# A change to a kernel

A Trainium2 kernel in raw Bass. Each change is traced through the code before it is run; then its result is given, and at the end why.

## The inputs

From the reference program:

~~~python
kernel_name = 'mk_prb_d2_jaxref_r8_1d309a'
~~~

The reference program's inputs, by name, type and shape:

~~~text
L0_attn_x: float32 [4, 512, 128]
L0_attn_gamma: float32 [128]
L0_attn_w_qkv: float32 [128, 3072]
L0_attn_temperature: float32 [16, 1, 1]
L0_attn_w_out: float32 [1024, 128]
L0_ffn_gate_w: float32 [64, 128]
L0_ffn_gate_bias: float32 [64]
L0_ffn_Wg: float32 [64, 88, 128]
L0_ffn_Wu: float32 [64, 88, 128]
L0_ffn_Wd: float32 [64, 128, 88]
L0_ffn_Sg: float32 [176, 128]
L0_ffn_Su: float32 [176, 128]
L0_ffn_Sd: float32 [128, 176]
L1_attn_enc_q: float32 [8, 128, 16]
L1_attn_enc_v: float32 [8, 128, 16]
L1_attn_metric_w1: float32 [128, 64]
L1_attn_metric_b1: float32 [64]
L1_attn_metric_w2: float32 [64, 128]
L1_attn_metric_b2: float32 [128]
L1_attn_base_metric: float32 [8, 16]
L1_attn_hebb_U: float32 [8, 16, 4]
L1_attn_hebb_V: float32 [8, 4, 16]
L1_attn_decoder: float32 [128, 128]
L1_ffn_fast_b: float32 [16, 16]
L1_ffn_w_fc: float32 [512, 128]
L1_ffn_w_proj: float32 [128, 512]
L1_ffn_u: float32 [512, 16]
L1_ffn_v: float32 [16, 128]
L1_ffn_gate: float32 []
~~~

## The kernel

This version passes the check below. Parts that the changes do not touch are left out, as marked.

~~~python
import numpy as np
import concourse.bass as bass
from concourse import mybir
from contextlib import ExitStack
F = mybir.dt.float32
FR = mybir.dt.float32r
BF = mybir.dt.bfloat16
ALU = mybir.AluOpType
ACT = mybir.ActivationFunctionType
AX = mybir.AxisListType.X
B, T, C = 4, 512, 128
NT = T // 128
HQ, DH = 16, 64
NE, NI = 64, 88
NF = 46
NR = 44
NH, HD = 8, 16
WIN, KTOP = 64, 32
PADK = WIN - 1
TQ = 16
WK = PADK + TQ
GT = 4
NG = T // (TQ * GT)
FAR = float(2.0 ** 59)
MAGIC = 12582912.0
TAKEN = -1.0
OUTSIDE = -1.0e30
SEL = 11
LAG = 3
# ... lines 30 to 41 stand in the diff
def constants():
    c = np.zeros((128, NCONST), np.float32)
    p = np.arange(128)
    def put(name, v):
        a, w = CONST[name]
        c[:v.shape[0], a:a + w] = v
# ... lines 48 to 50 left out
    put("tri", np.repeat(((j < i) * 1.0).reshape(1, 64), 128, 0))
    put("neglo", (p[:, None] % 32 >= 16) * -1.0)
    put("ones", np.ones((128, 128)))
    t = np.arange(TQ)
    put("e16", (t[:, None] == p[None, :] % TQ) * 1.0)
# ... lines 56 to 62 stand in the diff
    s = np.zeros((128, SEL, 128), np.float32)
    f = np.arange(SEL * 128).reshape(SEL, 128)
    for a in range(4):
        for e in range(16):
            hit = (f // NI == e) * 1.0
# ... lines 68 to 70 left out
def program(nc, d, out):
    ctx = ExitStack()
    with ctx:
        def sb(name, shape, dt=F):
            return ctx.enter_context(nc.sbuf_tensor(name, shape, dt))
# ... lines 76 to 80 left out
        queue = {k: [] for k in ("pe", "dve", "act", "pool", "sp")}
# ... lines 82 to 85 left out
        def put(eng, fn, waits, signal):
            need = []
            for name, value in waits:
                if seen[eng].get(name, 0) < value:
                    seen[eng][name] = value
                    need.append((name, value))
            queue[eng].append((need, fn, signal))
        def engine(eng):
            def emit(fn, *waits, signal=True):
                if not signal:
                    put(eng, fn, waits, None)
                    return None
                count[eng] += 1
                put(eng, fn, waits, (eng, 1))
                return eng, count[eng]
            return emit
        PE, DVE, SC, PO = engine("pe"), engine("dve"), engine("act"), engine("pool")
        loads = {}
        def DMA(name, dst, src, *waits):
            sem(name)
            loads[name] = loads.get(name, 0) + 16
            put("sp", lambda e: e.dma_start(dst, src), waits, (name, 16))
            return name, loads[name]
        def mm(dst, lhsT, rhs, *waits, start=True, stop=True, signal=False, loose=False):
            return PE(lambda e: e.matmul(dst, lhsT, rhs, start=start, stop=stop, skip_group_check=loose),
                      *waits, signal=signal)
        def tr(dst, src, ident, *waits, signal=False):
            return PE(lambda e: e.transpose(dst, src, ident), *waits, signal=signal)
        def tt(emit, dst, a, b, op, *waits):
            return emit(lambda e: e.tensor_tensor(dst, a, b, op), *waits)
        def ts(emit, dst, a, s1, s2, op0, op1, *waits):
            if op1 is None:
                return emit(lambda e: e.tensor_scalar(dst, a, s1, None, op0), *waits)
            return emit(lambda e: e.tensor_scalar(dst, a, s1, s2, op0, op1), *waits)
        def stt(dst, a, s, b, op0, op1, *waits, acc=None):
            return DVE(lambda e: e.scalar_tensor_tensor(dst, a, s, b, op0, op1, accum_out=acc), *waits)
        def act(dst, src, f, *waits, bias=0.0, scale=1.0, acc=None):
            return SC(lambda e: e.activation(dst, src, f, bias=bias, scale=scale, accum_out=acc), *waits)
        def copy(emit, dst, src, *waits):
            return emit(lambda e: e.tensor_copy(dst, src), *waits)
        def rcp(dst, src, *waits):
            return DVE(lambda e: e.reciprocal(dst, src), *waits)
        class Bank:
            def __init__(self, name):
                self.t = ctx.enter_context(nc.psum_tensor(name, [128, 512], F))
                self.free = []
        bG0, bG1, bU0, bU1, bR, bA, X0, X1 = [Bank(f"bank{i}") for i in range(8)]
        bG, bU = [bG0, bG1], [bU0, bU1]
        cst = sb("cst", [128, NCONST])
        def K(name, rows=128):
            a, w = CONST[name]
            return cst[0:rows, a:a + w]
        ident = K("ident")
        bd = K("bd")
        sel = sb("sel", [128, SEL * 128], FR)
        e16 = sb("e16", [TQ, 128], BF)
        band = sb("band", [TQ, WK], BF)
# ... lines 143 to 146 left out
        wqk = sb("wqk", [128, 2 * HQ * DH])
        wvT = sb("wvT", [128, 8, 128])
        wout = sb("wout", [128, 8, 128])
        gateT = sb("gateT", [128, NE])
        gbias = sb("gbias", [128, NE])
        tsc = sb("tsc", [128, 8])
        gs = sb("gs", [128, 1])
        encq = sb("encq", [128, 128])
        encv = sb("encv", [128, 128])
        w1 = sb("w1", [128, 64])
        b1 = sb("b1", [64, 1])
        w2 = sb("w2", [64, 128])
        mb = sb("mb", [128, 3])
        hbu = sb("hbu", [32, 2, 128])
        HB = sb("HB", [128, 128])
        dec = sb("dec", [128, 128])
        fbT = sb("fbT", [16, 16])
        vv = sb("vv", [16, 128])
        uT = sb("uT", [16, 512])
        gt = sb("gt", [16, 1])
        lr = sb("lr", [16, 128])
        WfT = sb("WfT", [128, 512])
        WpT = sb("WpT", [128, 4, 128])
        bsc = sb("bsc", [128, 2, 8])
        xs = sb("xs", [128, B * NT, 128])
        xHs = [sb(f"xH{i}", [128, T], FR) for i in range(2)]
        xLs = [sb(f"xL{i}", [128, T], FR) for i in range(2)]
        RW = [sb(f"RW{i}", [128, T], FR) for i in range(2)]
        xTs = [sb(f"xT{i}", [128, T]) for i in range(2)]
        HT = sb("HT", [128, T], FR)
        S = [sb(f"S{i}", [128, T]) for i in range(RING)]
        st = sb("st", [128, NT, 6])
        mv = sb("mv", [128, NT, 2])
        lnvs = [sb(f"lnv{i}", [128, 5, NT]) for i in range(2)]
        xn = sb("xn", [128, NT, 128])
        Gss = [sb(f"Gs{i}", [128, 128]) for i in range(2)]
        PR = sb("PR", [128, 1024])
        GWk = sb("GWk", [128, 1024])
        rk = sb("rk", [128, 512])
        rq = sb("rq", [128, 6, 8])
        z = sb("z", [128, 512])
        Rm = PR
        Ms = sb("Ms", [128, 128])
        sc = sb("sc", [128, NT * NE])
        sfc = sb("sfc", [128, NT * NE])
        wk8 = sb("wk8", [128, NT * NE])
        t1 = GWk
        m8r = sb("m8r", [128, NT, 8])
        rsum = sb("rsum", [128, 2, NT])
        rw2 = sb("rw2", [128, NT, 128])
# ... lines 197 to 203 stand in the diff
        kp = sb("kp", [128, PADK + T])
        ksq = sb("ksq", [128, PADK + T])
        mk2 = sb("mk2", [128, PADK + T])
        met = sb("met", [128, 16])
        hb = sb("hb", [64, 1])
        nmbd = sb("nmbd", [128, 128])
        nm79 = sb("nm79", [128, WK])
        hf = sb("hf", [128, T])
        hg = sb("hg", [128, T])
# ... lines 213 to 219 stand in the diff
        sm = [sb(f"sm{i}", [128, 3, GT]) for i in range(2)]
        wT = [sb(f"wT{i}", [128, GT * 128]) for i in range(2)]
        vw = [sb(f"vw{i}", [WK, GT, 128]) for i in range(2)]
        vd = nc.dram_tensor("vscratch", [B, PADK + T, 128], F, kind="Internal").ap()
        def flat(t):
            return t[:, :, :].rearrange("p a b -> p (a b)")
        lx = {}
# ... lines 227 to 230 left out
        l_c = DMA("ld_c", cst[:, :], d["consts"])
        DMA("ld_g", gateT[:, :], d["gateT"])
        l_g = DMA("ld_g", gbias[:, :], d["gbias"].to_broadcast([128, NE]))
        lw, at = [], 0
        def load_w(n):
            at = sum(CHUNKS[:n])
# ... lines 237 to 287 left out
        def setup1():
            def ternary(w3, scale, n, pieces, *waits):
                a = DVE(lambda e: e.tensor_reduce(scale[:, 0:pieces], w3, AX, ALU.add,
                                                  apply_absolute_value=True), *waits)
# ... lines 292 to 294 left out
                tmp = z[:, :].rearrange("p (a c) -> p a c", c=n1)
# ... lines 296 to 303 left out
                return r
            z_free = list(free["z"])
            a = ternary(rr[0][:, :].rearrange("p (a c) -> p a c", a=4), bsc[:, 0, :], 128, 4, l_b)
            z_free.append(a)
            yield
# ... lines 309 to 329 stand in the diff
            X0.free = [c2]
# ... lines 331 to 351 stand in the diff
            return n
        def route(b):
# ... lines 354 to 378 stand in the diff
                p = mm(X0.t[:, 0:128], xn[:, i, :], xn[:, i, :], l, *X0.free, start=(i == 0), stop=(i == NT - 1),
                       signal=(i == NT - 1))
            free["xn"] = [p]
            s3 = sfc[:, :].rearrange("p (i e) -> p i e", i=NT)
            a = tt(DVE, s3, sc[:, :].rearrange("p (i e) -> p i e", i=NT),
# ... lines 384 to 389 left out
            def tmp(k, w):
                at = 256 * k if k < 2 else 384 + 64 * k
# ... lines 392 to 433 left out
            free["sc"] = [m]
            for i in range(NT):
                w = wk8[:, NE * i:NE * i + NE].rearrange("p (a e) -> p a e", e=16)
                for k in range(2):
                    m = ts(DVE, rw2[:, i, :].rearrange("p (a k e) -> p a k e", k=2, e=16)[:, :, k, :], w,
# ... lines 439 to 468 stand in the diff
                p = mm(X0.t[:, k:k + 1], PR[:, 128 * k:128 * k + 128], K("ones")[:, 0:1], a, *X0.free,
                       signal=(k == 7))
# ... lines 471 to 490 stand in the diff
                s, k = h % 2, h // 2
                p = mm(X0.t[64 * s:64 * s + 64, DH * k:DH * k + DH], wqk[:, DH * h:DH * h + DH],
                       GWk[:, DH * h:DH * h + DH], c, *X0.free, signal=(h == HQ - 1))
            free["GWk"] = [p]
            z3 = z[:, :].rearrange("p (a e) -> p a e", e=DH)
# ... lines 496 to 536 stand in the diff
                        ALU.mult, ALU.add, p)
            X0.free = [a]
            attended[b] = a
            yield
        def experts():
# ... lines 542 to 548 left out
            def project(bank, n, at):
                b, w = n // NF, n % WRING
                hi, lo = Whi[w][:, at:at + 128], Wlo[w][:, at:at + 128]
                xH, xL = xHs[b % 2], xLs[b % 2]
# ... lines 553 to 557 left out
            for n in range(total + LAG):
# ... lines 559 to 577 left out
                if 0 <= m < total and m % NF < NR:
                    b1, i = m // NF, m % NF
# ... lines 580 to 589 left out
                if m >= 0:
                    i = m % NF
                    p = mm(bA.t[:, :], WdT[:, i, :], S[m % RING][:, :], t_h[m], *(bA.free if i == 0 else []),
                           start=(i == 0), stop=(i == NF - 1), signal=True)
                    free["S"][m % RING] = [p]
                    if i == NF - 1:
                        c = act(mo[:, :], bA.t[:, :], ACT.Copy, p, *free["mo"])
# ... lines 597 to 731 stand in the diff
                yield
            chosen = {}
            def choose(g):
                s = g % 2
                ed = Ed[(g // 2) % 2][:, GT * s:GT * s + GT, :]
                wk, w8, sums = Wk[s], m8[s], sm[s]
                lv = DMA(f"ld_v{s}", vw[s][:, :, :], vd_window(b, g * GT * TQ), vs, *free["vw"][s])
                last = [near[g // 2], *free["Wk"][s]]
                for r in range(KTOP // 8):
                    src = ed if r == 0 else wk
                    for i in range(GT):
                        a = DVE(lambda q, i=i, src=src, w8=w8: q.max(w8[:, i, :], src[:, i, :]), *last)
                    for i in range(GT):
                        c = DVE(lambda q, i=i, src=src, wk=wk, w8=w8: q.match_replace(
                            wk[:, i, :], w8[:, i, :], src[:, i, :], TAKEN), a)
                    last = [c]
                    yield
                for i in range(GT):
                    a = stt(wk[:, i, :], wk[:, i, :], TAKEN, ed[:, i, :], ALU.is_equal, ALU.mult, c,
                            acc=sums[:, 0, i:i + 1])
                if s == 1:
                    free["Ed"][(g // 2) % 2] = [a]
                c = ts(DVE, sums[:, 1, :], sums[:, 0, :], 1e-8, None, ALU.add, None, a)
                c = rcp(sums[:, 2, :], sums[:, 1, :], c)
                for i in range(GT):
                    c2 = ts(PO, wk[:, i, :], wk[:, i, :], sums[:, 2, i:i + 1], 1.0, ALU.mult, ALU.mult, c)
# ... lines 758 to 781 stand in the diff
                a = tt(PO, cT[:, t0:t0 + GT * TQ].rearrange("p (a t) -> p a t", a=GT), w4[:, :, 0, :], w4[:, :, 1, :],
                       ALU.add, a, hq, *free["cT"])
                free["wT"][s] = [a]
                lastc[:] = [a]
# ... lines 786 to 793 stand in the diff
            while work or live:
                live += work.pop(tick, [])
                live = [q for q in live if next(q, 0) is None]
                tick += 1
                yield
            free["mk2"] = lastp
            free["ksq"] = lastp
            a = tt(DVE, cT[:, :], cT[:, :], hf[:, :], ALU.add, *lastc)
            free["hf"] = [a]
            a = tt(DVE, cT[:, :], cT[:, :], kp[:, PADK:], ALU.mult, a)
# ... lines 804 to 815 stand in the diff
            live = list(gens)
            while live:
                live = [q for q in live if next(q, 0) is None]
                yield
        def vd_window(b, t0):
            rows = vd[b, t0:t0 + WK, :]
# ... lines 822 to 864 stand in the diff
                for s, v in waits:
                    eng.wait_ge(sems[s], v)
                ins = fn(eng)
                if signal is not None:
                    ins.then_inc(sems[signal[0]], signal[1])
        block = ctx.enter_context(nc.Block())
        @block.sync
        def _(eng):
# ... lines 873 to 877 left out
        def _(eng):
            run(eng, "pe")
        @block.vector
        def _(eng):
            run(eng, "dve")
        @block.scalar
        def _(eng):
# ... lines 885 to 943 left out
~~~

## The check

Each version is built for the chip and then run in the instruction-level simulator with its race detector on. The run must end, and the outputs must be finite and agree with the reference within bounds. A version can fail by a data race, a semaphore race, a deadlock, NaN or inf, wrong values, a read of memory that it has not written, or a refusal by the build. The simulator fills memory that was never written with NaN and refuses most reads of bytes that still belong to an earlier tile. The race detector takes semaphore waits and drains, with what follows from them, as order. Queue order serves between TensorE's matmuls and transposes, except in the row-tile case below; on another engine it does not order a compute instruction's write after an earlier compute instruction's read, whatever the distance. It also counts as data races, when nothing orders them, two engines on one PSUM bank and 32-partition quadrant, reads included; two matmuls from different row tiles of one tiling mode into one bank and quadrant; and two Pool instructions in which different Q7 cores both read or both write the same 16 partitions, the cores being counted from each operand's start partition. A wait on an engine's compute instruction covers its earlier compute instructions. Most reads of SBUF or PSUM bytes last written under another tensor's name are refused, padding included.

## Change 1, to the kernel above

~~~diff
--- before.py
+++ after.py
@@ -30,12 +30,14 @@
 RING = 5
 WRING = 3
 CHUNKS = [2, 4, 8, 16, 16]
-STEPS = [45, 130, 130, 115]
+STEPS = [60, 60, 60, 50]
+WINDOW_STEPS = 85
+POINTS = 4 * NF - 8
 counted = []
 CONST = {}
 _at = 0
 for _n, _w in (("ident", 128), ("bd", 128), ("tri", 64), ("neglo", 1), ("ones", 128), ("e16", 128),
-               ("band", WK), ("eps5", 1), ("eps8", 1)):
+               ("band", WK), ("eps8", 1)):
     CONST[_n] = (_at, _w)
     _at += _w
 NCONST = _at
@@ -56,7 +58,6 @@
     k = np.arange(WK)
     inside = (k[None] >= t[:, None]) & (k[None] <= t[:, None] + PADK)
     put("band", np.where(k[None] == t[:, None] + PADK, FAR, np.where(inside, 0.0, -FAR)))
-    put("eps5", np.full((128, 1), 1e-5))
     put("eps8", np.full((128, 1), 1e-8))
     return c
 def selectors():
@@ -197,7 +198,7 @@
         mo = sb("mo", [128, T])
         st1 = sb("st1", [128, NT, 6])
         mv1 = sb("mv1", [128, NT, 2])
-        ln1 = sb("ln1", [128, 5, NT])
+        ln1 = sb("ln1", [128, 3, NT])
         yn = mo[:, :].rearrange("p (a c) -> p a c", a=NT)
         vt = yn
         yT = sb("yT", [128, T])
@@ -213,7 +214,7 @@
         cT = hg
         rr = [sb(f"rr{i}", [128, T]) for i in range(2)]
         Qb = [r[:, :].rearrange("p (a c) -> p a c", a=GT) for r in rr]
-        Qs = sb("Qs", [128, GT, 128])
+        Qs = [sb(f"Qs{i}", [128, GT, 128]) for i in range(2)]
         Ed = [sb(f"Ed{i}", [128, 2 * GT, WK]) for i in range(2)]
         Wk = [sb(f"Wk{i}", [128, GT, WK]) for i in range(2)]
         m8 = [sb(f"m8{i}", [128, GT, 8]) for i in range(2)]
@@ -309,21 +310,21 @@
             p = mm(X0.t[0:16, 0:128], fbT[:, :], vv[:, :], l_b, *X0.free, signal=True)
             c = ts(DVE, lr[:, :], X0.t[0:16, 0:128], gt[:, 0:1], None, ALU.mult, None, p)
             for k in range(4):
-                mm(X1.t[:, 128 * k:128 * k + 128], rr[0][:, 128 * k:128 * k + 128], ident, a, *X1.free,
+                mm(X0.t[:, 128 * k:128 * k + 128], rr[0][:, 128 * k:128 * k + 128], ident, a, c, *X0.free,
                    start=True, stop=False)
-                p = mm(X1.t[:, 128 * k:128 * k + 128], lr[:, :], uT[:, 128 * k:128 * k + 128], c,
+                p = mm(X0.t[:, 128 * k:128 * k + 128], lr[:, :], uT[:, 128 * k:128 * k + 128], c,
                        start=False, stop=True, signal=(k == 3))
-            c = act(WfT[:, :], X1.t[:, :], ACT.Copy, p)
-            X1.free = [c]
+            c = act(WfT[:, :], X0.t[:, :], ACT.Copy, p)
+            X0.free = [c]
             free["rr"][0] = [p]
             yield
             a = ternary(rr[1][:, :].rearrange("p (a c) -> p a c", a=1), bsc[:, 1, :], 512, 1, l_b)
             free["z"] = [a]
             for k in range(4):
-                p = tr(X1.t[:, 128 * k:128 * k + 128], rr[1][:, 128 * k:128 * k + 128], ident, a, *X1.free,
+                p = tr(X0.t[:, 128 * k:128 * k + 128], rr[1][:, 128 * k:128 * k + 128], ident, a, *X0.free,
                        signal=(k == 3))
-            c = act(WpT[:, :, :], X1.t[:, :].rearrange("p (a c) -> p a c", a=4), ACT.Copy, p)
-            X1.free = [c]
+            c = act(WpT[:, :, :], X0.t[:, :].rearrange("p (a c) -> p a c", a=4), ACT.Copy, p)
+            X0.free = [c]
             free["rr"][1] = [p]
             p = mm(X0.t[:, 0:128], hbu[:, 0, :], hbu[:, 1, :], c, *X0.free, signal=True)
             c2 = act(HB[:, :], X0.t[:, 0:128], ACT.Copy, p)
@@ -331,21 +332,21 @@
             t = stt(mb[:, 2:3], mb[:, 0:1], 0.1, mb[:, 1:2], ALU.mult, ALU.add, l_b)
             ready["second"] = [c2, t]
             yield
-        def layernorm(x, stats, agg, s, y, waits, extra, root):
-            for i in range(NT):
-                a = DVE(lambda e, i=i: e.bn_stats(stats[:, i, :], x[:, i, :]), *waits)
-            for i in range(NT):
-                a2 = DVE(lambda e, i=i: e.bn_aggr(agg[:, i, :], stats[:, i, :]), a)
-            yield
-            if root:
-                act(s[:, 0, :], agg[:, :, 1], ACT.Sqrt, a2, l_c, bias=K("eps5"))
-                r = act(s[:, 2, :], agg[:, :, 1], ACT.Sqrt, scale=float(C))
-                yield
-                q = rcp(s[:, 1, :], s[:, 0, :], r)
-            else:
-                r = act(s[:, 0, :], agg[:, :, 1], ACT.Ln, a2, l_c, bias=K("eps5"))
-                q = act(s[:, 1, :], s[:, 0, :], ACT.Exp, r, scale=-0.5)
-                yield
+        def rsqrt(y, v, tmp, *waits):
+            r = act(y, v, ACT.Ln, *waits)
+            r = act(y, y, ACT.Exp, r, scale=-0.5)
+            yield
+            t = stt(tmp, y, -0.5, y, ALU.mult, ALU.mult, r)
+            t = tt(DVE, tmp, tmp, v, ALU.mult, t)
+            return stt(y, tmp, 1.5, y, ALU.add, ALU.mult, t)
+        def layernorm(x, stats, agg, s, y, waits, extra):
+            for i in range(NT):
+                a = DVE(lambda e, i=i: e.bn_stats(stats[:, i, :], x[:, i, :]), l_c, *waits)
+            for i in range(NT):
+                a = DVE(lambda e, i=i: e.bn_aggr(agg[:, i, :], stats[:, i, :]), a)
+            a = ts(DVE, s[:, 0, :], agg[:, :, 1], 1e-5, None, ALU.add, None, a)
+            yield
+            q = yield from rsqrt(s[:, 1, :], s[:, 0, :], s[:, 2, :], a)
             for i in range(NT):
                 n = ts(DVE, y[:, i, :], x[:, i, :], agg[:, i, 0:1], s[:, 1, i:i + 1], ALU.subtract, ALU.mult,
                        q, *extra)
@@ -354,25 +355,27 @@
             x = xs[:, NT * b:NT * b + NT, :]
             xTb, xH, xL, lnv, Gs = xTs[b % 2], xHs[b % 2], xLs[b % 2], lnvs[b % 2], Gss[b % 2]
             RWb = RW[b % 2]
-            n = yield from layernorm(x, st, mv, lnv, xn, [lx[b]], free["xn"], True)
-            a = tt(DVE, lnv[:, 3, :], lnv[:, 2, :], lnv[:, 1, :], ALU.mult, n)
-            a = ts(DVE, lnv[:, 3, :], lnv[:, 3, :], 1e-12, None, ALU.max, None, a)
-            rn = rcp(lnv[:, 4, :], lnv[:, 3, :], a)
-            for i in range(NT):
-                p = tr(X0.t[:, 128 * i:128 * i + 128], xn[:, i, :], ident, n, *X0.free, signal=(i == NT - 1))
-            yield
+            n = yield from layernorm(x, st, mv, lnv, xn, [lx[b]], free["xn"])
+            a = stt(lnv[:, 3, :], mv[:, :, 1], float(C), lnv[:, 1, :], ALU.mult, ALU.mult, n)
+            a = tt(DVE, lnv[:, 3, :], lnv[:, 3, :], lnv[:, 1, :], ALU.mult, a)
+            a = ts(DVE, lnv[:, 3, :], lnv[:, 3, :], 1e-24, None, ALU.max, None, a)
+            for i in range(NT):
+                p = tr(X0.t[:, 128 * i:128 * i + 128], xn[:, i, :], ident, n, l_c, *X0.free, signal=(i == NT - 1))
+            rn = yield from rsqrt(lnv[:, 4, :], lnv[:, 3, :], lnv[:, 2, :], a)
             c = act(xTb[:, :], X0.t[:, :], ACT.Copy, p, *free["xT"][b % 2])
             X0.free = [c]
-            h = act(xH[:, :], xTb[:, :], ACT.Copy, c)
+            h = act(xH[:, :], xTb[:, :], ACT.Copy, c, *free["xH"][b % 2])
             xready[b] = tt(PO, xL[:, :], xTb[:, :], xH[:, :].bitcast(F), ALU.subtract, h)
             for i in range(NT):
-                l = ts(DVE, xn[:, i, :], xn[:, i, :], lnv[:, 4, i:i + 1], None, ALU.mult, None, rn, p)
-            for i in range(NT):
-                p = mm(X1.t[:, NE * i:NE * i + NE], xTb[:, 128 * i:128 * i + 128], gateT[:, :], c, l_g, *X1.free,
+                l = ts(PO, xn[:, i, :], xn[:, i, :], lnv[:, 4, i:i + 1], 1.0, ALU.mult, ALU.mult, rn, p)
+            yield
+            for i in range(NT):
+                p = mm(X0.t[:, NE * i:NE * i + NE], xTb[:, 128 * i:128 * i + 128], gateT[:, :], c, l_g, *X0.free,
                        signal=(i == NT - 1))
             yield
-            e = act(sc[:, :], X1.t[:, 0:NT * NE], ACT.Exp, p, *free["sc"], scale=-1.0)
-            X1.free = [e]
+            e = act(sc[:, :], X0.t[:, 0:NT * NE], ACT.Exp, p, *free["sc"], scale=-1.0)
+            X0.free = [e]
+            yield
             a = ts(DVE, sc[:, :], sc[:, :], 1.0, None, ALU.add, None, e)
             a = rcp(sc[:, :], sc[:, :], a)
             for i in range(NT):
@@ -439,30 +442,31 @@
                            rsum[:, 1, i:i + 1], 2.5, ALU.mult, ALU.mult, a, *free["rw2"])
             yield
             for i in range(NT):
-                p = tr(X1.t[:, 128 * i:128 * i + 128], rw2[:, i, :], ident, m, *X1.free, signal=(i == NT - 1))
+                p = tr(X0.t[:, 128 * i:128 * i + 128], rw2[:, i, :], ident, m, *X0.free, signal=(i == NT - 1))
             free["rw2"] = [p]
             yield
-            h = act(HT[:, :], X1.t[:, :], ACT.Copy, p, *free["HT"])
-            m = stt(RWb[:, :], HT[:, :].bitcast(F), K("neglo"), X1.t[:, :], ALU.mult, ALU.add, h, *free["RW"][b % 2])
-            X1.free = [m]
+            h = act(HT[:, :], X0.t[:, :], ACT.Copy, p, *free["HT"])
+            m = stt(RWb[:, :], HT[:, :].bitcast(F), K("neglo"), X0.t[:, :], ALU.mult, ALU.add, h, *free["RW"][b % 2])
+            X0.free = [m]
             free["HT"] = [m]
             rwready[b] = m
             yield
         def attend(b):
             x = xs[:, NT * b:NT * b + NT, :]
             xTb, lnv, Gs, g = xTs[b % 2], lnvs[b % 2], Gss[b % 2], gready[b]
-            gw = [X0, X1]
             for k in range(2):
                 h = slice(512 * k, 512 * k + 512)
-                p = mm(gw[k].t[:, :], Gs[:, :], wqk[:, h], g, ready["wqk"], *gw[k].free, signal=True)
-                a = tt(DVE, PR[:, h], gw[k].t[:, :], wqk[:, h], ALU.mult, p, *free["PR"])
-                gw[k].free = [a]
+                p = mm(X0.t[:, :], Gs[:, :], wqk[:, h], g, ready["wqk"], *X0.free, signal=True)
+                yield
+                a = tt(DVE, PR[:, h], X0.t[:, :], wqk[:, h], ALU.mult, p, *free["PR"])
+                X0.free = [a]
                 yield
             for k in range(2):
                 h = slice(512 * k, 512 * k + 512)
-                p = mm(gw[k].t[:, :], Gs[:, :], wqk[:, 1024 + 512 * k:1536 + 512 * k], *gw[k].free, signal=True)
-                c = act(GWk[:, h], gw[k].t[:, :], ACT.Copy, p, *free["GWk"])
-                gw[k].free = [c]
+                p = mm(X0.t[:, :], Gs[:, :], wqk[:, 1024 + 512 * k:1536 + 512 * k], *X0.free, signal=True)
+                yield
+                c = act(GWk[:, h], X0.t[:, :], ACT.Copy, p, *free["GWk"])
+                X0.free = [c]
                 yield
             free["Gs"][b % 2] = [p]
             for k in range(8):
@@ -471,20 +475,24 @@
             yield
             r1 = ts(DVE, rq[:, 0, :], X0.t[:, 0:8], 1e-24, None, ALU.max, None, p, *free["rq"])
             X0.free = [r1]
-            a = tt(DVE, PR[:, :], GWk[:, :], wqk[:, 1024:2048], ALU.mult, c, p)
+            a = tt(PO, PR[:, :], GWk[:, :], wqk[:, 1024:2048], ALU.mult, c, p)
+            yield
             v = PR[:, :].rearrange("p (a s e) -> p a s e", s=2, e=DH)
             for s in range(2):
-                p = mm(X1.t[64 * s:64 * s + 64, :].rearrange("p (a e) -> p a e", e=DH), K("ones")[:, 0:64],
-                       v[:, :, s, :], a, *X1.free, signal=(s == 1))
+                p = mm(X0.t[64 * s:64 * s + 64, :].rearrange("p (a e) -> p a e", e=DH), K("ones")[:, 0:64],
+                       v[:, :, s, :], a, *X0.free, signal=(s == 1))
             free["PR"] = [p]
             yield
-            r = ts(DVE, rk[:, :], X1.t[:, :], 1e-24, None, ALU.max, None, p)
-            X1.free = [r]
-            act(rq[:, 1, :], rq[:, 0, :], ACT.Sqrt, r1)
-            r = act(rk[:, :], rk[:, :], ACT.Sqrt, r)
-            yield
-            r1 = rcp(rq[:, 2, :], rq[:, 1, :], r)
-            rkt = rcp(rk[:, :], rk[:, :], r)
+            r = ts(DVE, rk[:, :], X0.t[:, :], 1e-24, None, ALU.max, None, p)
+            X0.free = [r]
+            k0, kt = PR[:, 0:512], PR[:, 512:1024]
+            e = act(k0, rk[:, :], ACT.Ln, r, p)
+            e = act(k0, k0, ACT.Exp, e, scale=-0.5)
+            r1 = yield from rsqrt(rq[:, 2, :], rq[:, 0, :], rq[:, 1, :], r1)
+            a = tt(PO, kt, k0, k0, ALU.mult, e)
+            a = tt(PO, kt, kt, rk[:, :], ALU.mult, a)
+            a = ts(PO, kt, kt, -0.5, 1.5, ALU.mult, ALU.add, a)
+            rkt = tt(PO, rk[:, :], k0, kt, ALU.mult, a)
             rqt = tt(DVE, rq[:, 3, :], rq[:, 2, :], tsc[:, :], ALU.mult, r1, ready["tsc"])
             yield
             for h in range(HQ):
@@ -496,41 +504,44 @@
             def wide(v):
                 return v.unsqueeze(2).to_broadcast([128, 8, DH])
             yield
+            yield
             a = tt(DVE, z[:, :], X0.t[:, :], rk[:, :], ALU.mult, p, rkt, *free["z"])
             X0.free = [a]
-            a = tt(DVE, z3, z3, wide(rq[:, 3, :]), ALU.mult, a, rqt)
+            a = tt(PO, z3, z3, wide(rq[:, 3, :]), ALU.mult, a, rqt)
+            yield
             m = DVE(lambda e: e.tensor_reduce(rq[:, 4, :], z3, AX, ALU.max), a)
-            a = tt(DVE, z3, z3, wide(rq[:, 4, :]), ALU.subtract, m)
+            a = tt(PO, z3, z3, wide(rq[:, 4, :]), ALU.subtract, m)
             yield
             a = act(z[:, :], z[:, :], ACT.Exp, a)
             yield
             m = DVE(lambda e: e.tensor_reduce(rq[:, 5, :], z3, AX, ALU.add), a)
             m = rcp(rq[:, 0, :], rq[:, 5, :], m)
-            a = tt(DVE, z3, z3, wide(rq[:, 0, :]), ALU.mult, m)
+            a = tt(PO, z3, z3, wide(rq[:, 0, :]), ALU.mult, m)
             free["rq"] = [a]
             yield
-            for h in range(HQ):
-                s, k = h % 2, h // 2
-                bank = (X0, X1)[k // 4]
-                p = mm(bank.t[64 * s:64 * s + 64, 128 * (k % 4):128 * (k % 4) + 128],
-                       z3[64 * s:64 * s + 64, k, :], wout[64 * s:64 * s + 64, k, :], a, *bank.free,
-                       signal=(h % 8 == 7))
-                if h % 8 == 7:
-                    c = act(Rm[:, 512 * (k // 4):512 * (k // 4) + 512], bank.t[:, :], ACT.Copy, p, *free["PR"])
-                    bank.free = [c]
-                    yield
+            for k in range(2):
+                for h in range(8 * k, 8 * k + 8):
+                    s, i = h % 2, h // 2
+                    p = mm(X0.t[64 * s:64 * s + 64, 128 * (i % 4):128 * (i % 4) + 128],
+                           z3[64 * s:64 * s + 64, i, :], wout[64 * s:64 * s + 64, i, :], a, *X0.free,
+                           signal=(h % 8 == 7))
+                yield
+                c = act(Rm[:, 512 * k:512 * k + 512], X0.t[:, :], ACT.Copy, p, rkt)
+                X0.free = [c]
+                yield
             free["z"] = [p]
-            yield
             for k in range(8):
-                p = mm(X1.t[:, 0:128], wvT[:, k, :], Rm[:, 128 * k:128 * k + 128], c, *X1.free,
+                p = mm(X0.t[:, 0:128], wvT[:, k, :], Rm[:, 128 * k:128 * k + 128], c, *X0.free,
                        start=(k == 0), stop=(k == 7), signal=(k == 7))
             free["PR"] = [p]
             yield
-            a = ts(DVE, Ms[:, :], X1.t[:, 0:128], gs[:, 0:1], None, ALU.mult, None, p, ready["gs"])
-            X1.free = [a]
+            a = ts(DVE, Ms[:, :], X0.t[:, 0:128], gs[:, 0:1], None, ALU.mult, None, p, ready["gs"])
+            X0.free = [a]
+            yield
             for i in range(NT):
                 p = mm(X0.t[:, 128 * i:128 * i + 128], xTb[:, 128 * i:128 * i + 128], Ms[:, :], a, *X0.free,
                        signal=(i == NT - 1))
+            free["xT"][b % 2] = [p]
             yield
             for i in range(NT):
                 a = stt(x[:, i, :], X0.t[:, 128 * i:128 * i + 128], lnv[:, 4, i:i + 1], x[:, i, :],
@@ -597,135 +608,141 @@
                         bA.free = [c]
                         moready[m // NF] = c
                 yield n
-        def second(b):
+        def dense(b):
+            x = xs[:, NT * b:NT * b + NT, :]
+            while b not in yready:
+                yield
+            for i in range(NT):
+                r = PR[:, 512 * (i % 2):512 * (i % 2) + 512]
+                for k in range(4):
+                    p = mm(X0.t[:, 128 * k:128 * k + 128], WfT[:, 128 * k:128 * k + 128],
+                           yT[:, 128 * i:128 * i + 128], *yready[b], *X0.free, signal=(k == 3))
+                yield
+                a = act(r, X0.t[:, :], ACT.Relu, p, *free["PR"])
+                X0.free = [a]
+                a = tt(PO, r, r, r, ALU.mult, a)
+                yield
+                for k in range(4):
+                    p = mm(X0.t[:, 0:128], r[:, 128 * k:128 * k + 128], WpT[:, k, :], a, *X0.free,
+                           start=(k == 0), stop=(k == 3), signal=(k == 3))
+                free["PR"] = [p]
+                yield
+                a = tt(DVE, x[:, i, :], x[:, i, :], X0.t[:, 0:128], ALU.add, p)
+                X0.free = [a]
+                yield
+            free["yT"].append(p)
+            densed[b] = a
+        def second(b, main, bd_, bg):
             x = xs[:, NT * b:NT * b + NT, :]
             xf = x.rearrange("p a c -> p (a c)")
-            for i in range(NT):
-                p = tr(X0.t[:, 128 * i:128 * i + 128], mo[:, 128 * i:128 * i + 128], ident, moready[b], *X0.free,
+            while b not in moready:
+                yield
+            for i in range(NT):
+                p = tr(main.t[:, 128 * i:128 * i + 128], mo[:, 128 * i:128 * i + 128], ident, moready[b], *main.free,
                        signal=(i == NT - 1))
             yield
-            a = tt(DVE, xf, xf, X0.t[:, :], ALU.add, p, attended[b])
-            X0.free = [a]
-            n = yield from layernorm(x, st1, mv1, ln1, yn, [a], [p], True)
-            for i in range(NT):
-                p = tr(X1.t[:, 128 * i:128 * i + 128], yn[:, i, :], ident, n, *X1.free, signal=(i == NT - 1))
-            yield
-            y = act(yT[:, :], X1.t[:, :], ACT.Copy, p, *free["yT"])
-            X1.free = [y]
-            yield
-            pq = mm(X0.t[:, :], encq[:, :], yT[:, :], y, *ready["second"], *X0.free, signal=True)
-            for i in range(NT):
-                pv = mm(X1.t[:, 128 * i:128 * i + 128], yT[:, 128 * i:128 * i + 128], encv[:, :], *X1.free,
+            a = tt(DVE, xf, xf, main.t[:, :], ALU.add, p, attended[b])
+            main.free = [a]
+            n = yield from layernorm(x, st1, mv1, ln1, yn, [a], [p])
+            yield
+            for i in range(NT):
+                p = tr(main.t[:, 128 * i:128 * i + 128], yn[:, i, :], ident, n, *main.free, signal=(i == NT - 1))
+            yield
+            y = act(yT[:, :], main.t[:, :], ACT.Copy, p, *free["yT"])
+            main.free = [y]
+            yready[b] = [y, n, *ready["second"]]
+            yield
+            pq = mm(main.t[:, :], encq[:, :], yT[:, :], *yready[b], *main.free, signal=True)
+            yield
+            kq = act(kp[:, PADK:], main.t[:, :], ACT.Relu, pq, *free["kp"], acc=met[:, 0:1])
+            main.free = [kq]
+            a = DVE(lambda e: e.tensor_reduce(met[:, 1:2], kp[:, PADK::8], AX, ALU.add), kq)
+            a = ts(DVE, met[:, 2:3], met[:, 0:1], 1.0 / T, None, ALU.mult, None, kq)
+            a = stt(met[:, 3:4], met[:, 1:2], 0.5 / (T // 8), met[:, 2:3], ALU.mult, ALU.add, a)
+            kpad = copy(PO, kp[:, 0:PADK], kp[:, PADK:PADK + 1].to_broadcast([128, PADK]), kq)
+            yield
+            for i in range(NT):
+                pv = mm(main.t[:, 128 * i:128 * i + 128], yT[:, 128 * i:128 * i + 128], encv[:, :], *main.free,
                         signal=(i == NT - 1))
-            yield
-            kq = act(kp[:, PADK:], X0.t[:, :], ACT.Relu, pq, *free["kp"], acc=met[:, 0:1])
-            X0.free = [kq]
-            v = act(vt.rearrange("p a c -> p (a c)"), X1.t[:, :], ACT.Relu, pv)
-            X1.free = [v]
+            free["yT"] = [pv]
+            sq = act(ksq[:, :], kp[:, :], ACT.Square, kpad, *free["ksq"])
+            yield
+            v = act(vt.rearrange("p a c -> p (a c)"), main.t[:, :], ACT.Relu, pv, p)
+            main.free = [v]
             DMA(f"st_v{b}", vd[b, PADK:, :].rearrange("(i p) c -> p i c", p=128), vt[:, :, :], v)
             vs = DMA(f"st_v{b}", vd[b, 0:PADK, :].unsqueeze(0), vt[0:1, 0:1, :].to_broadcast([1, PADK, 128]))
             free["mo"] = [vs]
             yield
-            kpad = copy(DVE, kp[:, 0:PADK], kp[:, PADK:PADK + 1].to_broadcast([128, PADK]), kq)
-            a = DVE(lambda e: e.tensor_reduce(met[:, 1:2], kp[:, PADK::8], AX, ALU.add), kq)
-            a = ts(DVE, met[:, 2:3], met[:, 0:1], 1.0 / T, None, ALU.mult, None, kq)
-            a = stt(met[:, 3:4], met[:, 1:2], 0.5 / (T // 8), met[:, 2:3], ALU.mult, ALU.add, a)
-            sq = act(ksq[:, :], kp[:, :], ACT.Square, kpad, *free["ksq"])
-            yield
-            p = mm(X1.t[0:64, 0:1], w1[:, :], met[:, 3:4], a, *X1.free, signal=True)
-            yield
-            h = act(hb[:, :], X1.t[0:64, 0:1], ACT.Gelu, p, bias=b1[:, 0:1])
-            yield
-            p = mm(X1.t[:, 8:9], w2[:, :], hb[:, :], h, signal=True)
-            a = stt(met[:, 4:5], X1.t[:, 8:9], 0.1, mb[:, 2:3], ALU.mult, ALU.add, p)
-            X1.free = [a]
+            p = mm(main.t[0:64, 0:1], w1[:, :], met[:, 3:4], a, *main.free, signal=True)
+            yield
+            h = act(hb[:, :], main.t[0:64, 0:1], ACT.Gelu, p, bias=b1[:, 0:1])
+            yield
+            p = mm(main.t[:, 8:9], w2[:, :], hb[:, :], h, signal=True)
+            yield
+            a = stt(met[:, 4:5], main.t[:, 8:9], 0.1, mb[:, 2:3], ALU.mult, ALU.add, p)
+            main.free = [a]
             a = stt(met[:, 5:6], met[:, 4:5], -1.0, met[:, 4:5], ALU.mult, ALU.min, a)
-            tok = {}
-            def softplus(a):
-                e = act(met[:, 6:7], met[:, 5:6], ACT.Exp, a)
-                yield
-                a = ts(DVE, met[:, 7:8], met[:, 6:7], 1.0, None, ALU.add, None, e)
-                e = act(met[:, 8:9], met[:, 7:8], ACT.Ln, a)
-                a = ts(DVE, met[:, 9:10], met[:, 7:8], -1.0, None, ALU.add, None, a)
-                f0 = ts(DVE, met[:, 10:11], met[:, 9:10], 0.0, None, ALU.is_equal, None, a)
-                a = tt(DVE, met[:, 9:10], met[:, 9:10], met[:, 10:11], ALU.add, f0)
-                a = rcp(met[:, 11:12], met[:, 9:10], a)
-                yield
-                f1 = tt(DVE, met[:, 12:13], met[:, 8:9], met[:, 10:11], ALU.add, e, a)
-                f1 = tt(DVE, met[:, 12:13], met[:, 12:13], met[:, 6:7], ALU.mult, f1)
-                a = tt(DVE, met[:, 13:14], met[:, 12:13], met[:, 11:12], ALU.mult, f1)
-                a = stt(met[:, 14:15], met[:, 4:5], 0.0, met[:, 13:14], ALU.max, ALU.add, a)
-                a = ts(DVE, met[:, 15:16], met[:, 14:15], -1.0, None, ALU.mult, None, a)
-                yield
-                tok["m2"] = ts(DVE, mk2[:, :], kp[:, :], met[:, 14:15], 2.0, ALU.mult, ALU.mult, a, kpad,
-                               *free["mk2"])
-                ts(DVE, nmbd[:, :], bd, met[:, 15:16], None, ALU.mult, None)
-                tok["nb"] = ts(DVE, nm79[:, :], K("ones")[:, 0:WK], met[:, 15:16], None, ALU.mult, None)
-                yield
-            def dense():
-                for k in range(4):
-                    w = rr[k % 2]
-                    p = mm(X0.t[:, :], WfT[:, 128 * k:128 * k + 128], yT[:, :], *X0.free, signal=True)
-                    yield
-                    r = act(w[:, :], X0.t[:, :], ACT.Relu, p, *free["rr"][k % 2])
-                    X0.free = [r]
-                    r = tt(PO, w[:, :], w[:, :], w[:, :], ALU.mult, r)
-                    yield
-                    for i in range(NT):
-                        p = mm(X1.t[:, 128 * i:128 * i + 128], w[:, 128 * i:128 * i + 128], WpT[:, k, :], r,
-                               *(X1.free if k == 0 else []), start=(k == 0 and i == 0), stop=(k == 3), loose=True,
-                               signal=(i == NT - 1))
-                    free["rr"][k % 2] = [p]
-                    yield
-                free["yT"] = [p]
-                a = tt(DVE, xf, xf, X1.t[:, :], ALU.add, p)
-                X1.free = [a]
-                tok["dense"] = a
-                p = mm(X0.t[:, :], bd, ksq[:, PADK:], sq, *X0.free, signal=True)
-                yield
-                g = ts(DVE, hg[:, :], X0.t[:, :], float(np.float32(0.2)) ** 2, 0.1, ALU.is_gt, ALU.mult, p, *free["hg"])
-                a = ts(DVE, hf[:, :], X0.t[:, :], 1e-12, None, ALU.max, None, *free["hf"])
-                X0.free = [a]
-                a = act(hf[:, :], hf[:, :], ACT.Ln, a)
-                a = act(hf[:, :], hf[:, :], ACT.Exp, a, scale=-0.5)
-                p = mm(X1.t[:, :], HB[:, :], kp[:, PADK:], *X1.free, signal=True)
-                yield
-                a = tt(DVE, hg[:, :], hg[:, :], hf[:, :], ALU.mult, a, g)
-                tok["hq"] = tt(DVE, hf[:, :], hg[:, :], X1.t[:, :], ALU.mult, p, a)
-                X1.free = [tok["hq"]]
-                yield
-            for _ in together(softplus(a), dense()):
-                yield
-            m2, nb, hq = tok["m2"], tok["nb"], tok["hq"]
+            p = mm(main.t[:, :], bd, ksq[:, PADK:], sq, *main.free, signal=True)
+            yield
+            g = ts(DVE, hg[:, :], main.t[:, :], float(np.float32(0.2)) ** 2, 0.1, ALU.is_gt, ALU.mult, p, *free["hg"])
+            h = ts(DVE, hf[:, :], main.t[:, :], 1e-24, None, ALU.max, None, *free["hf"])
+            main.free = [h]
+            e = act(met[:, 6:7], met[:, 5:6], ACT.Exp, a)
+            h = act(hf[:, :], hf[:, :], ACT.Ln, h)
+            h = act(hf[:, :], hf[:, :], ACT.Exp, h, scale=-0.5)
+            a = ts(DVE, met[:, 7:8], met[:, 6:7], 1.0, None, ALU.add, None, e)
+            e = act(met[:, 8:9], met[:, 7:8], ACT.Ln, a)
+            p = mm(main.t[:, :], HB[:, :], kp[:, PADK:], *main.free, signal=True)
+            a = ts(DVE, met[:, 9:10], met[:, 7:8], -1.0, None, ALU.add, None, a)
+            f0 = ts(DVE, met[:, 10:11], met[:, 9:10], 0.0, None, ALU.is_equal, None, a)
+            a = tt(DVE, met[:, 9:10], met[:, 9:10], met[:, 10:11], ALU.add, f0)
+            a = rcp(met[:, 11:12], met[:, 9:10], a)
+            yield
+            f1 = tt(DVE, met[:, 12:13], met[:, 8:9], met[:, 10:11], ALU.add, e, a)
+            f1 = tt(DVE, met[:, 12:13], met[:, 12:13], met[:, 6:7], ALU.mult, f1)
+            a = tt(DVE, met[:, 13:14], met[:, 12:13], met[:, 11:12], ALU.mult, f1)
+            a = stt(met[:, 14:15], met[:, 4:5], 0.0, met[:, 13:14], ALU.max, ALU.add, a)
+            a = ts(DVE, met[:, 15:16], met[:, 14:15], -1.0, None, ALU.mult, None, a)
+            m2 = ts(DVE, mk2[:, :], kp[:, :], met[:, 14:15], 2.0, ALU.mult, ALU.mult, a, kpad, *free["mk2"])
+            ts(DVE, nmbd[:, :], bd, met[:, 15:16], None, ALU.mult, None)
+            nb = ts(DVE, nm79[:, :], K("ones")[:, 0:WK], met[:, 15:16], None, ALU.mult, None)
+            a = tt(DVE, hg[:, :], hg[:, :], hf[:, :], ALU.mult, h, g)
+            hq = tt(DVE, hf[:, :], hg[:, :], main.t[:, :], ALU.mult, p, a)
+            main.free = [hq]
             bd4 = bd.rearrange("p (h t) -> p h t", h=NH).unsqueeze(1).to_broadcast([128, GT, NH, TQ])
             near = {}
             lastp, lastc = [], [hq]
             def distances(pair):
                 ed = Ed[pair % 2]
+                ef = flat(ed)
+                a, a2 = [None, None], [None, None]
                 for k in range(2):
                     t0 = (2 * pair + k) * GT * TQ
-                    qb = Qb[k]
-                    a = tt(PO, qb.rearrange("p a (h t) -> p a h t", h=NH),
-                           kp[:, PADK + t0:PADK + t0 + GT * TQ].rearrange("p (a t) -> p a t", a=GT).unsqueeze(2)
-                           .to_broadcast([128, GT, NH, TQ]), bd4, ALU.mult, kq, *free["rr"][k])
+                    a[k] = tt(PO, Qb[k].rearrange("p a (h t) -> p a h t", h=NH),
+                              kp[:, PADK + t0:PADK + t0 + GT * TQ].rearrange("p (a t) -> p a t", a=GT).unsqueeze(2)
+                              .to_broadcast([128, GT, NH, TQ]), bd4, ALU.mult, kq, *free["rr"][k])
                     yield
-                    a2 = act(Qs[:, :, :], qb, ACT.Square, a, *free["Qs"])
+                for k in range(2):
+                    a2[k] = act(Qs[k][:, :, :], Qb[k], ACT.Square, a[k], *free["Qs"][k])
                     yield
+                yield
+                for k in range(2):
+                    t0 = (2 * pair + k) * GT * TQ
+                    bank = bd_[k]
                     for i in range(GT):
-                        o = X0.t[:, WK * i:WK * i + WK]
+                        o = bank.t[:, WK * i:WK * i + WK]
                         w = slice(t0 + TQ * i, t0 + TQ * i + WK)
-                        mm(o, qb[:, i, :], mk2[:, w], a, m2, *X0.free, start=True, stop=False)
+                        mm(o, Qb[k][:, i, :], mk2[:, w], a[k], m2, *bank.free, start=True, stop=False)
                         mm(o, nmbd[:, :], ksq[:, w], nb, sq, start=False, stop=False)
-                        mm(o, Qs[:, i, :], nm79[:, :], a2, start=False, stop=False)
+                        mm(o, Qs[k][:, i, :], nm79[:, :], a2[k], start=False, stop=False)
                         p = mm(o, e16[:, :], band[:, :], ready["band"], start=False, stop=True, signal=(i == GT - 1))
                     free["rr"][k] = [p]
-                    free["Qs"] = [p]
+                    free["Qs"][k] = [p]
                     yield
-                    e = act(flat(ed)[:, GT * WK * k:GT * WK * (k + 1)], X0.t[:, 0:GT * WK], ACT.Relu, p,
+                    e = act(ef[:, GT * WK * k:GT * WK * (k + 1)], bank.t[:, 0:GT * WK], ACT.Relu, p,
                             *free["Ed"][pair % 2], scale=-1.0)
-                    X0.free = [e]
+                    bank.free = [e]
                 lastp[:] = [p]
-                ef = flat(ed)
                 e = act(ef, ef, ACT.Ln, e, bias=K("eps8"))
                 e = act(ef, ef, ACT.Exp, e, scale=0.5)
                 near[pair] = act(ef, ef, ACT.Exp, e, scale=-1.0)
@@ -758,24 +775,24 @@
                 chosen[g] = c2, lv
                 yield
             def gather(g):
-                s, t0 = g % 2, g * GT * TQ
+                s, t0, bank = g % 2, g * GT * TQ, bg[g % 2]
                 wk = Wk[s]
                 c2, lv = chosen[g]
                 for i in range(GT):
-                    p = tr(X1.t[0:WK, 128 * i:128 * i + 128], wk[:, i, :], ident, c2, *X1.free, signal=(i == GT - 1))
+                    p = tr(bank.t[0:WK, 128 * i:128 * i + 128], wk[:, i, :], ident, c2, *bank.free, signal=(i == GT - 1))
                 free["Wk"][s] = [p]
                 yield
-                c = act(wT[s][0:WK, :], X1.t[0:WK, :], ACT.Copy, p, *free["wT"][s])
+                c = act(wT[s][0:WK, :], bank.t[0:WK, :], ACT.Copy, p, *free["wT"][s])
                 yield
                 for i in range(GT):
-                    p = mm(X1.t[:, 128 * i:128 * i + 128], vw[s][:, i, :], wT[s][0:WK, 128 * i:128 * i + 128], c, lv,
+                    p = mm(bank.t[:, 128 * i:128 * i + 128], vw[s][:, i, :], wT[s][0:WK, 128 * i:128 * i + 128], c, lv,
                            signal=(i == GT - 1))
                 free["vw"][s] = [p]
                 yield
                 a = tt(DVE, wT[s][:, :].rearrange("p (a n) -> p a n", a=GT),
-                       X1.t[:, :].rearrange("p (a n) -> p a n", a=GT),
+                       bank.t[:, :].rearrange("p (a n) -> p a n", a=GT),
                        bd.unsqueeze(1).to_broadcast([128, GT, 128]), ALU.mult, p)
-                X1.free = [a]
+                bank.free = [a]
                 w4 = wT[s][:, :].rearrange("p (a h t) -> p a h t", a=GT, h=NH)
                 a = tt(PO, w4[:, :, 0:4, :], w4[:, :, 0:4, :], w4[:, :, 4:8, :], ALU.add, a)
                 a = tt(PO, w4[:, :, 0:2, :], w4[:, :, 0:2, :], w4[:, :, 2:4, :], ALU.add, a)
@@ -786,8 +803,8 @@
                 yield
             work = {}
             for g in range(NG):
-                work.setdefault(6 * g + 8, []).append(choose(g))
-                work.setdefault(6 * g + 8 + 5, []).append(gather(g))
+                work.setdefault(6 * g + 10, []).append(choose(g))
+                work.setdefault(6 * g + 19, []).append(gather(g))
                 if g % 2 == 0:
                     work.setdefault(6 * g, []).append(distances(g // 2))
             live, tick = [], 0
@@ -804,12 +821,14 @@
             free["kp"] = [a, *lastp]
             yield
             for i in range(NT):
-                p = mm(X0.t[:, 128 * i:128 * i + 128], cT[:, 128 * i:128 * i + 128], dec[:, :], a, *X0.free,
+                p = mm(main.t[:, 128 * i:128 * i + 128], cT[:, 128 * i:128 * i + 128], dec[:, :], a, *main.free,
                        signal=(i == NT - 1))
             free["hg"] = [p]
             yield
-            a = tt(DVE, xf, xf, X0.t[:, :], ALU.add, p, tok["dense"])
-            X0.free = [a]
+            while b not in densed:
+                yield
+            a = tt(DVE, xf, xf, main.t[:, :], ALU.add, p, densed[b])
+            main.free = [a]
             DMA("st_out", out[b].rearrange("(i p) c -> p i c", p=128), x, a)
             yield
         def together(*gens):
@@ -822,43 +841,46 @@
             return bass.AP(rows.tensor, rows.offset, [[128, WK], [TQ * 128, GT], [1, 128]])
         ready = {}
         free = {k: [] for k in ("xn", "sc", "rw2", "HT", "PR", "GWk", "rq", "z", "mo", "yT", "kp", "ksq", "mk2", "hf",
-                                "hg", "cT", "Qs")}
-        for k, n in (("xT", 2), ("xH", 2), ("RW", 2), ("Gs", 2), ("S", RING), ("W", WRING), ("rr", 2), ("Ed", 2),
+                                "hg", "cT")}
+        for k, n in (("xT", 2), ("xH", 2), ("RW", 2), ("Gs", 2), ("S", RING), ("W", WRING), ("rr", 2), ("Qs", 2), ("Ed", 2),
                      ("Wk", 2), ("wT", 2), ("vw", 2)):
             free[k] = [[] for _ in range(n)]
-        xready, rwready, gready, moready, attended = {}, {}, {}, {}, {}
-        def beside(b):
+        xready, rwready, gready, moready, attended, yready, densed = {}, {}, {}, {}, {}, {}, {}
+        def first(b):
             if b == 0:
                 yield from setup0()
             yield from attend(b)
             if b == 0:
                 yield from setup1()
-            if b > 0:
-                yield from second(b - 1)
+            else:
+                yield from dense(b - 1)
             if b + 1 < B:
                 yield from route(b + 1)
+        class Side:
+            def __init__(self, gen, begin, end, steps):
+                self.gen, self.begin, self.end, self.steps, self.done = gen, begin, end, steps, 0
+            def advance(self, at, finish):
+                while finish or self.done * (self.end - self.begin) < (at - self.begin) * self.steps:
+                    if next(self.gen, 0) is not None:
+                        break
+                    self.done += 1
         for _ in route(0):
             pass
-        side, done, points = beside(0), 0, 4 * NF - 8
-        steps = STEPS
-        now, at = 0, 0
+        sides, now, at = [], -1, 0
         for n in experts():
+            if n < B * NF and n // NF > now:
+                now, at = n // NF, 0
+                sides = [Side(first(now), 0, POINTS, STEPS[now])]
+                if now > 0:
+                    sides.append(Side(second(now - 1, X1, [X1, X1], [X1, X1]), 4 * LAG + 4, POINTS, WINDOW_STEPS))
             at += 1
-            if n // NF != now and n < B * NF and n % NF == NF - 1:
-                pass
-            if n < B * NF and n // NF > now:
-                now = n // NF
-                side, done, at = beside(now), 0, 1
-            last = n % NF == NF - 1 and at == 4 * NF
-            while done * points < at * steps[now] or last:
-                if next(side, 0) is not None:
-                    break
-                done += 1
-            if last:
-                counted.append(done)
-        for _ in side:
-            pass
-        for _ in second(B - 1):
+            for q in sides:
+                q.advance(at, False)
+            if n < B * NF and at == 4 * NF:
+                counted.append([q.done for q in sides])
+                for _ in together(*[q.gen for q in sides]):
+                    pass
+        for _ in together(dense(B - 1), second(B - 1, X1, bG, bU)):
             pass
         def run(eng, name):
             for waits, fn, signal in queue[name]:
~~~

### Trace

1. The diff, in order.
- Constants: new step counts, `WINDOW_STEPS`, `POINTS`; `eps5` leaves `CONST` and `constants()`.
- Buffers: `ln1` shrinks to 3 rows; `Qs` becomes two tiles.
- `setup1`: X1 becomes X0.
- `rsqrt` replaces Sqrt plus reciprocal; `layernorm` is rewritten.
- `route`: X0 only, xn scaling on Pool, a `free["xH"]` wait.
- `attend`: X0 only, several ops on Pool, PR halves as scratch, `free["xT"]` set.
- `dense` becomes its own generator over X0, PR, yT.
- `second`: takes banks `main`, `bd_`, `bg`; inside windows all are X1.
- `gather`: ticks and bank change.
- Driver: `Side` objects, `yready`, `densed`.

2. `setup1`. The first product lands in X0[0:16,0:128], and `c` on DVE reads it. The four-block loop now lists `a, c, *X0.free`, so that read precedes the overwrite. Each later X0 write waits for the ACT copy. `ready["second"]` holds `c2`, an ACT count above the WfT and WpT copies. Closed.

3. `rsqrt`: tmp=-0.5·y·y, times v, then (tmp+1.5)·y is the Newton step. Each line waits for the one before. The second use in `route` rewrites `lnv[:,2]`, last read by the final `stt` of the first use; the normalising `ts` waited on that as `q`, so DVE is past it. ACT now writes `lnv[:,4]`, read two batches earlier by DVE and Pool; ACT waits on a fresh DVE count above those reads, and the Pool read precedes them through l, the Gram product and attend. `ln1` rows used are 0, 1, 2: in bounds. The norm: C·var·r·r clamped at 1e-24, then rsqrt, equals the old reciprocal of a norm clamped at 1e-12.

4. `route`. Pool scaling of xn waits `rn` and `p`, and `p` is still the transpose at that point. The Gram product waits `l`, and `free["xn"]` takes it. X0 goes transpose, copy, gate product, Exp, Gram, each behind `X0.free`. Where experts release xH stands in omitted lines; the new list on xH only adds waits. Could `free["xT"]=[p]` from attend hide a later expert release? Attend of batch b is emitted about halfway through window b, and the last projection of that batch at its end, so an expert release would be the later assignment.

5. PR in attend. Pool writes PR after `c, p`, where p is the last ones-column product. The two 64-row products wait on Pool's `a`. Then `r` waits p, and ACT writes PR[0:512] waiting `r, p`. Pool writes PR[512:1024] after `e`, so after p too. Rm writes wait `rkt`, the last Pool reader of both halves. GWk: is Pool's read released? The ones product waited on Pool's `a`, and the later per-head product that becomes `free["GWk"]` follows on PE. `rk`: Pool overwrites it after ACT's Ln read (through `e`) and its own read (through `a`). DVE of the next batch overwrites rk after z's read: Pool waited on that DVE op and DVE then waited on Pool. z3 alternates Pool, DVE, Pool, ACT, DVE, Pool with a wait at each handover; `free["rq"]` is the last Pool op. Pool touches only SBUF here.

6. `dense`. For i=0 the four products give hidden×token blocks in X0; ACT Relu to PR[0:512], Pool squares in place, PE accumulates four chunks into X0[:,0:128], DVE adds into x[:,0,:]. i=1 uses PR[512:1024], i=2 returns to the first half; each Relu waits `free["PR"]`. The x add waits p, whose chain waited `n` from `yready`, the last layernorm reader of x. Second's final add waits `densed[b]`.

7. yT release. Second assigns `[pv]`, dense appends. Suppose dense ended before pv was emitted: its reads would be earlier on PE, and a wait on pv covers them, queue order serving between TensorE instructions. If after, the append stays. Closed both ways.

8. X1 shared by distances and gather inside windows. Distances started at tick T=12j: #1,#2 Pool; #3,#4 ACT; #5 empty; #6 (T+5) matmuls k=0; #7 (T+6) ACT read k=0, matmuls k=1; #8 (T+7) ACT read, `bank.free=[e]`. Gather begins at 6g+19 and holds X1 for four ticks. Even g: 12j+7 to 12j+10; odd g: 12j+1 to 12j+4. Does tick 12j+7 collide? `live += work.pop(tick, [])` puts the new gather last, so distances reads and sets `bank.free` first, and the transposes wait on `e`. First trip: g=0 at 19, pair 1 from 12 reads at 19. Middle: g=3 at 37 to 40, pair 3 from 36 writes at 41. Last: g=7 at 61, alone. No overlap.

9. Slot ticks. choose(g) starts at 6g+10; `near` for even g is emitted at 6g+7. chosen is set at 6g+14, before 6g+19. choose(g+2) at 6g+22 reads `free["Wk"]` (set 6g+19) and `free["vw"]` (set 6g+21). Ed[0] is rewritten at tick 30; choose(1) releases it at 20. rr and both Qs are released at ticks T+5 and T+6, reused at T+12 on.

10. Rest of `second`. `v` overwrites yn in mo and waits p, the yn transposes. Pool's pad copy waits `kq`, which waited `free["kp"]`; Square waits kpad. `main.free=[h]` covers g, an earlier DVE read. The w2 product has no free wait but waits Gelu, the reader. hg is written by Pool after `hq`. nmbd follows m2, which waited the old lastp. hf clamped at 1e-24 gives about 1e12, finite, times a zero gate.

11. Driver. `now=-1` builds the sides at n=0. At at=184 `together` finishes both; dense waits for `yready` and second for `densed`, and each comes without the other's end, so Python terminates. Every wait names an instruction already emitted, so no cycle. The tail uses X0, X1, bG, bU after experts end; the `free` settings of bG and bU are in omitted lines. moready[b] is emitted before the generator of second(b) is first advanced.

12. Growth is about 2 KiB from the second `Qs`; the total cannot be formed. No printed line leaves an access unordered. The riskiest new access is X1 passed between distances and gather at tick 12j+7, closed by the append order of `live` with `bank.free=[e]`. The forecast is a pass, with leftover risk in omitted lines that might still use X1 or eps5, and in space.

Verdict before the run: it passes the check (chance of passing: 80 in 100).

### Result

The version passed the check.

## Why change 1 passed

A near version failed with a data race:

~~~text
RaceCondition: Single-core race (core 0)
READ(cst) without proper synchronization with prior op WRITE(cst) that updates ld_c to 16, but this READ only waited on ld_c >= 0. The prior op is SDMA packets on HWDGE queue of SP (qSPDynamicHW) engines 0,1,2,3,4,5,6,7,8,9,10,11,12,13,14,15 (#1 on engine 0).
Prior Instruction I-53 :  SP DMACopy out=[dt.float32@cst_set:[[657, 128], [1, 657]]] in=[dt.float32@in_consts_set:[[657, 128], [1, 657]]] queue=qSPDynamicHW mode=Copy oob_is_err=True cce_op=AluOpType.bypass single_packet=False ant_dge_precooked=True  update:S[ld_c]+=16
[cut]
~~~

From that version to this one:

~~~diff
--- before.py
+++ after.py
@@ -342,5 +342,5 @@
         def layernorm(x, stats, agg, s, y, waits, extra):
             for i in range(NT):
-                a = DVE(lambda e, i=i: e.bn_stats(stats[:, i, :], x[:, i, :]), *waits)
+                a = DVE(lambda e, i=i: e.bn_stats(stats[:, i, :], x[:, i, :]), l_c, *waits)
             for i in range(NT):
                 a = DVE(lambda e, i=i: e.bn_aggr(agg[:, i, :], stats[:, i, :]), a)
@@ -361,5 +361,5 @@
             a = ts(DVE, lnv[:, 3, :], lnv[:, 3, :], 1e-24, None, ALU.max, None, a)
             for i in range(NT):
-                p = tr(X0.t[:, 128 * i:128 * i + 128], xn[:, i, :], ident, n, *X0.free, signal=(i == NT - 1))
+                p = tr(X0.t[:, 128 * i:128 * i + 128], xn[:, i, :], ident, n, l_c, *X0.free, signal=(i == NT - 1))
             rn = yield from rsqrt(lnv[:, 4, :], lnv[:, 3, :], lnv[:, 2, :], a)
             c = act(xTb[:, :], X0.t[:, :], ACT.Copy, p, *free["xT"][b % 2])
~~~

The easiest place to break was the load of `cst`. The old `layernorm` carried its `l_c` wait on the ACT instruction with `bias=K("eps5")`. DVE then waited for ACT, and the transposes waited for DVE through `n`, so their read of `ident` followed the load. `ident` is a slice of `cst`.

Change 1 removes `eps5` and that ACT instruction. The new `rsqrt` waits only for what it is given. The passing version puts `l_c` in two places: on `bn_stats` on DVE, and on `tr(X0.t[:, 128 * i:128 * i + 128], xn[:, i, :], ident, n, l_c, *X0.free, ...)` on PE. The first makes every later DVE instruction follow the load, and also whatever waits for one; the second orders the PE queue directly.

The near version differs in those two `l_c` arguments alone. Its message reports a READ of `cst` that "only waited on ld_c >= 0" against DMA I-53, which updates `ld_c` to 16. The printed part does not name the reader; it is likely the first transpose through `ident` in `route(0)`.

The deciding rule is in the task's check, which takes semaphore waits, with what follows from them, as order, and in the message. The Trainium skill's page on DMA agrees: only the full increment of 16 means that all data has landed.

On a chip. No chip run of this version is shown, and a pass in the simulator leaves that open.

The trace in hindsight. The forecast rested on steps 8 and 9, where the recount agrees: distances makes its last read of X1 at 12j+7, gathers hold it at 12j+7 to 12j+10 and 12j+1 to 12j+4, and `choose` sets `chosen` at 6g+14.

The trace still missed the risk that the near version shows. Step 1 records that `eps5` leaves and step 4 treats the transposes, but no step lists the `l_c` wait that left with the removed ACT instruction, nor the two that replace it.

Steps 4, 11 and 12 rested partly on omitted lines: the experts' release of xH, the tail's bank releases, remaining uses of X1 or `eps5`, and space. The pass settles these for the simulator and the build only.

To carry over. When a change removes an instruction that carried the only wait on a constants load, list every engine that still reads that buffer and find the wait, direct or through another engine, that now orders its first read.
